# A change to a kernel

A Trainium2 kernel in raw Bass. Each change is traced through the code before it is run; then its result is given, and at the end why.

## The inputs

The reference program's inputs, by name, type and shape:

~~~text
x: float32 [128, 64, 128]
adj: float32 [64, 64]
L0_gnn_W1: float32 [128, 128]
L0_gnn_b1: float32 [128]
L0_gnn_W2: float32 [128, 128]
L0_gnn_b2: float32 [128]
L0_ffn_Wg: float32 [128, 8]
L0_ffn_bg: float32 [8]
L0_ffn_W1: float32 [8, 128, 512]
L0_ffn_b1: float32 [8, 512]
L0_ffn_W2: float32 [8, 512, 128]
L0_ffn_b2: float32 [8, 128]
L1_gnn_Wg0: float32 [128, 128]
L1_gnn_bg0: float32 [128]
L1_gnn_Wg1: float32 [128, 128]
L1_gnn_bg1: float32 [128]
L1_gnn_Wih: float32 [4, 512, 128]
L1_gnn_Whh: float32 [4, 512, 128]
L1_gnn_bih: float32 [4, 512]
L1_gnn_bhh: float32 [4, 512]
L1_ffn_W1: float32 [128, 512]
L1_ffn_b1: float32 [512]
L1_ffn_Wg: float32 [512, 8]
L1_ffn_bg: float32 [8]
L1_ffn_Wd: float32 [8, 512, 128]
L1_ffn_bd: float32 [8, 128]
~~~

## The kernel

This version passes the check below. Parts that the changes do not touch are left out, as marked.

~~~python
from contextlib import ExitStack
import concourse.bass as bass
from concourse import mybir
F32 = mybir.dt.float32
I32 = mybir.dt.int32
BF16 = mybir.dt.bfloat16
ALU = mybir.AluOpType
ACT = mybir.ActivationFunctionType
AX = mybir.AxisListType
ds = bass.ds
P = 128
N = 64
D = 128
B = 128
TILES = B * N // P
GT = 4
GROUPS = TILES // GT
GC = GT * P
HID = 512
C = HID // P
E = 8
EPS = 1e-5
SKIPS = 4
# ... lines 24 to 30 stand in the diff
BIAS_ROWS = SKIPS * GATES + E * C + C + 1
STEPS = N - 2
HALF = N // 2
# ... lines 34 to 40 left out
AHEAD = 8
TINY = 1e-30
NUDGE = 1e-15
HUGE = 1e12
STRETCH = 4.0
# ... lines 46 to 51 stand in the diff
    def __init__(self, eng, sem):
        self.eng, self.sem, self.n = eng, sem, 0
# ... lines 54 to 57 left out
    def put(self, ins):
        ins.then_inc(self.sem, 1)
        self.n += 1
        return self.n
    def need(self, n):
        if n:
            self.eng.wait_ge(self.sem, n)
    def reset(self):
        if self.n:
            self.eng.wait_ge(self.sem, self.n)
            self.eng.sem_inc(self.sem, -self.n)
        self.n = 0
def sweep(eng, step, last=GROUPS):
# ... lines 71 to 83 left out
        def sb(name, shape, dtype=F32):
            return own.enter_context(nc.sbuf_tensor("h_" + name, shape, dtype))
        def col(name, rows=P):
            return sb(name, [rows, 1])[:, :]
        pivot, minus = sb("pivot", [P, P]), sb("minus", [P, N])
        M = sb("M", [N, P])
# ... lines 90 to 92 left out
        half_B, root = sb("half_B", [P, N]), sb("root", [P, N])
        deg, scale, offd = sb("deg", [P, N]), sb("scale", [P, N]), sb("offd", [N, N])
# ... lines 95 to 105 left out
        both, upper_half, lower_half = (sb(n, [P, P], BF16) for n in ("both", "upper_half", "lower_half"))
        swap, below = sb("swap", [P, P]), sb("below", [P, P])
        diag2, coup2, need = sb("diag2", [P, HALF]), sb("coup2", [P, HALF]), sb("need", [P, N])
# ... lines 109 to 119 left out
        rows, rows2 = sb("rows", [BIAS_ROWS, P]), sb("rows2", [SKIPS * GATES, P])
        ps, ident, ones, BDU, BDUT, BDAT = k.ps, k.ident, k.ones, k.BDU, k.BDUT, k.BDAT
# ... lines 122 to 131 left out
        ch, s_load = k.ch, k.s_load
        block = own.enter_context(nc.Block())
# ... lines 134 to 191 left out
            def normalized(g, tiles):
                if g >= 2:
                    pool.wait_ge(s_tokens, g - 1)
                for j in range(tiles):
                    n = g * GT + j
                    last = pool.tensor_scalar(k.ZB[g % 2][:, j * P:(j + 1) * P], k.X[:, n, :], k.mean[:, n:n + 1],
                                              k.rstd[:, n:n + 1], ALU.subtract, ALU.mult)
                last.then_inc(s_z, 1)
# ... lines 200 to 289 left out
            def normalized(g):
                if g >= 2:
                    act.wait_ge(s_tokens, g - 1)
                for j in range(GT // 2, GT):
                    n = g * GT + j
                    last = act.activation(k.ZB[g % 2][:, j * P:(j + 1) * P], k.X[:, n, :], ACT.Identity,
                                          bias=k.vb[:, n:n + 1], scale=k.rstd[:, n:n + 1])
                last.then_inc(s_za, 1)
# ... lines 298 to 662 left out
        last = dve.bn_stats(k.st6[:, ds(g * GT + j, 1), :].rearrange("p a s -> p (a s)"),
                            k.X[:, ds(g * GT + j, 1), :].rearrange("p a d -> p (a d)"))
    last.then_inc(s_stats, 1)
def norm_scale(dve, k, link, s_std, s_std_done):
    me, ve, mo, vo = k.st6[:, :, 1], k.st6[:, :, 2], k.st6[:, :, 4], k.st6[:, :, 5]
# ... lines 668 to 671 left out
    link(dve.scalar_tensor_tensor(out=k.va[:, :], in0=k.va[:, :], scalar=0.25, in1=k.vb[:, :],
                                  op0=ALU.mult, op1=ALU.add))
# ... lines 674 to 687 left out
        last = dve.tensor_scalar(k.ZB[u][:, j * P:(j + 1) * P],
                                 k.X[:, ds(g * GT + j, 1), :].rearrange("p a d -> p (a d)"),
                                 k.mean[:, ds(g * GT + j, 1)], k.rstd[:, ds(g * GT + j, 1)],
                                 ALU.subtract, ALU.mult)
# ... lines 692 to 699 left out
    s_stats, mixed, h_ready, dn_done, o_ready, back_done, added = (
        sem("a_" + n) for n in "stats mixed h dn o back added".split())
# ... lines 702 to 705 left out
        block = own.enter_context(nc.Block())
# ... lines 707 to 726 left out
        def _(act):
            for g in range(GROUPS):
                u = g % 2
                act.wait_ge(mixed, g + 1)
                if g >= 2:
                    act.wait_ge(dn_done, g - 1)
                act.activation(HT[u][:, :], MIX[u][:, :], ACT.Relu, bias=k.b_g0up[:, :]).then_inc(h_ready, 1)
# ... lines 734 to 759 left out
    link(dve.tensor_reduce(out=m, in_=scores, axis=AX.X, op=ALU.max))
# ... lines 761 to 763 left out
    link(dve.tensor_reduce(out=top, in_=t, axis=AX.X, op=ALU.max))
    link(dve.tensor_tensor(out, t, top[:, :, None].to_broadcast([P, tiles, E]), ALU.is_equal))
def rows_of_tiles(dram):
    return dram.rearrange("(t p) d -> p t d", p=P)
# ... lines 768 to 779 left out
    z_ready, turned, turned_sb, logits, logits_sb, s_ex, s_exd = (
        sem("b_z"), sem("b_turned"), sem("b_turned_sb"), sem("b_logits"), sem("b_logits_sb"),
        sem("b_ex"), sem("b_exd"))
    kept = [sem(f"b_kept{u}") for u in range(2)]
    TR, GA = [k.ps[0], k.ps[1]], [k.ps[2], k.ps[3]]
# ... lines 785 to 789 left out
        block = own.enter_context(nc.Block())
        @block.sync
        def _(sp):
            keep_normalized(sp, k, z, z_ready, kept)
# ... lines 794 to 859 left out
def gate1(nc, k, sem, z):
    s_std, s_std_done, z_ready, turned, turned_sb, up, gelu, scores, scores_sb, logits, logits_sb, s_ex, s_exd = (
        sem(f"j_{n}") for n in "std std_done z turned turned_sb up gelu scores scores_sb logits logits_sb ex exd".split())
    kept = [sem(f"j_kept{u}") for u in range(2)]
    TR, UP, SC, GA = k.ps[0:2], k.ps[2:6], k.ps[6], k.ps[7]
    with ExitStack() as own:
        H = [own.enter_context(nc.sbuf_tensor(f"j_H{u}", [P, C, GC], F32)) for u in range(2)]
# ... lines 867 to 870 left out
        block = own.enter_context(nc.Block())
        @block.sync
        def _(sp):
            keep_normalized(sp, k, z, z_ready, kept)
# ... lines 875 to 961 left out
def route(nc, k, sem, tag, choices, slots, block):
    marks, counted, oh_ready, ab_ready, oh_used, listed, placed = (
        sem(f"{tag}_{n}") for n in "marks counted oh ab used listed placed".split())
    n = len(choices)
    cols_, tiles = slots // P, slots // block
    most = B * N // block
    RANK, TOT, LIST, SEATS = k.ps[0], k.ps[1], k.ps[2], k.ps[3]
    s_kept = sem(f"{tag}_kept")
    DEEP = 4
    with ExitStack() as own:
        def mine(name, shape, dtype=F32):
            return own.enter_context(nc.sbuf_tensor(f"{tag}_{name}", shape, dtype))
        M, tot, S, slot, prod = (mine(x, [P, E, TILES]) for x in ("M", "tot", "S", "slot", "prod"))
        ones = mine("ones", [P, E * TILES])
        cnt, nb, end, off = (mine(x, [P, E]) for x in ("cnt", "nb", "end", "off"))
        fill, steps = mine("fill", [P, E, most]), mine("steps", [P, most])
        te, ef = mine("te", [1, tiles, E]), mine("ef", [1, tiles])
        pos = mine("pos", [P, TILES])
        part = mine("part", [P, TILES], I32)
        before_lo = [mine(f"before_lo{c}", [P, TILES]) for c in range(n)]
        hi = [mine(f"hi{c}", [P, TILES]) for c in range(n)]
        above = [mine(f"above{b}", [P, P]) for b in range(DEEP)]
        summed = mine("summed", [P, cols_])
        ohh = [mine(f"ohh{b}", [P, cols_]) for b in range(DEEP)]
        zero = mine("zero", [P, cols_])
        program = own.enter_context(nc.Block())
# ... lines 988 to 990 left out
            def by_expert(buf):
                return buf[:, :, :].rearrange("p t e -> p e t")
# ... lines 993 to 1048 left out
        def _(act):
            act.wait_ge(placed, 1)
            with act.Fori(0, TILES * n // DEEP) as i:
                for b in range(DEEP):
                    t, c = i * (DEEP // n) + b // n, b % n
                    act.wait_ge(oh_used, i * DEEP + (b + 1))
                    act.activation(above[b][:, :], k.irow[:, 0:P], ACT.Sign,
                                   bias=before_lo[c][:, ds(t, 1)]).then_inc(ab_ready, 1)
        @program.tensor
        def _(pe):
            pe.wait_ge(marks, 1)
            pe.matmul(RANK[:, :], k.upper[:, :], M[:, :, :].rearrange("p e t -> p (e t)"), start=True, stop=True)
            pe.matmul(TOT[:, :], k.ones[:, :], M[:, :, :].rearrange("p e t -> p (e t)"),
                      start=True, stop=True).then_inc(counted, 1)
            pe.matmul(LIST[:, 0:cols_], k.ident[:, :], zero[:, :], start=True, stop=False)
            with pe.Fori(0, TILES * n // DEEP) as i:
                for b in range(DEEP):
                    pe.wait_ge(oh_ready, i * DEEP + (b + 1))
                    pe.wait_ge(ab_ready, i * DEEP + (b + 1))
                    pe.matmul(LIST[:, 0:cols_], above[b][:, :], ohh[b][:, :], start=False, stop=False).then_inc(oh_used, 1)
# ... lines 1069 to 1074 stand in the diff
    fetched, stored = ([sem(f"{tag}_{n}{u}") for u in range(2)] for n in ("fetched", "stored"))
    TR, UP, Y = k.ps[0:2], [k.ps[2:4], k.ps[4:6]], k.ps[6:8]
    NT, HALVES = slots // SLOT_TILE, SLOT_TILE // P
    yt = rows_of_tiles(y)
    with ExitStack() as own:
        def mine(name, shape, dtype=F32):
            return [own.enter_context(nc.sbuf_tensor(f"{tag}_{name}{u}", shape, dtype)) for u in range(2)]
        idx = [mine(f"idx{h}_", [P, 1], I32) for h in range(HALVES)]
        Z, ZT, ys = mine("Z", [P, HALVES, P]), mine("ZT", [P, SLOT_TILE]), mine("ys", [P, HALVES, D])
        H = mine("H", [P, C, SLOT_TILE])
        w1, b1 = mine("w1", [P, HID]), mine("b1", [P, C])
        block = own.enter_context(nc.Block())
# ... lines 1087 to 1136 left out
            def turn_out(t, u):
                act.wait_ge(turned, t + 1)
                act.activation(ZT[u][:, :], TR[u][:, 0:SLOT_TILE], ACT.Copy).then_inc(turned_sb, 1)
# ... lines 1140 to 1155 left out
        def _(pe):
            def turn(t, u, r):
                pe.wait_ge(fetched[u], (r + 1) * (16 * HALVES))
                if not (isinstance(t, int) and t < 2):
                    pe.wait_ge(turned_sb, t - 1)
                for h in range(HALVES):
                    last = pe.transpose(TR[u][:, h * P:(h + 1) * P], Z[u][:, h, :], k.ident[:, :])
                last.then_inc(turned, 1)
            def step(t, u, r):
# ... lines 1165 to 1180 left out
                if not first:
# ... lines 1182 to 1192 left out
                    last.then_inc(dn, 1)
            sweep(pe, step, NT)
        @block.sync
        def _(sp):
            def step(t, u, r):
                if isinstance(t, int) and t == NT:
                    return
                sp.wait_ge(y_ready, t + 1)
                sp.dma_start(yt[:, ds(t * HALVES, HALVES), :], ys[u][:, :, :]).then_inc(stored[u], 16)
# ... lines 1202 to 1207 stand in the diff
        if n >= FETCHES:
            pool.wait_ge(used, n + 1 - FETCHES)
        for f in range(2):
            t, c = tile_of(n, f)
            pool.indirect_dma_start(Y[b][f][:, :], None, y,
                                    bass.IndirectOffsetOnAxis(ap=k.seat[c][:, t:t + 1], axis=0)
                                    ).then_inc(fetched[b], 16)
def combine1(nc, k, sem, y, out_tok):
    used, s_out = (sem(f"v_{n}") for n in "used out".split())
    fetched = [sem(f"v_fetched{b}") for b in range(FETCHES)]
    STEPS_ = TILES // 2
    with ExitStack() as own:
        Y = [[own.enter_context(nc.sbuf_tensor(f"v_Y{u}{f}", [P, D], F32)) for f in range(2)] for u in range(FETCHES)]
        block = own.enter_context(nc.Block())
        @block.gpsimd
        def _(pool):
            fetch_rows(pool, k, y, Y, fetched, used, lambda s, f: (s * 2 + f, 0), STEPS_)
        @block.vector
        def _(dve):
            with dve.Fori(0, STEPS_ // FETCHES) as i:
                for b in range(FETCHES):
                    dve.wait_ge(fetched[b], i * 32 + 32)
                    for f in range(2):
                        t = i * (2 * FETCHES) + (2 * b + f)
                        xt = k.X[:, ds(t, 1), :].rearrange("p a d -> p (a d)")
                        last = dve.scalar_tensor_tensor(out=xt, in0=Y[b][f][:, :], scalar=k.W1[:, ds(t, 1)],
                                                        in1=xt, op0=ALU.mult, op1=ALU.add)
                    last.then_inc(used, 1)
        @block.sync
        def _(sp):
            with sp.Fori(0, STEPS_) as s:
                sp.wait_ge(used, s + 1)
                sp.dma_start(out_tok[:, ds(s * 2, 2), :], k.X[:, ds(s * 2, 2), :]).then_inc(s_out, 16)
            sp.wait_ge(s_out, 16 * STEPS_)
def inverse_root(dve, link, k, v, out, bits, half, t):
    link(dve.tensor_scalar(bits.bitcast(I32), v.bitcast(I32), 1, None, ALU.logical_shift_right))
    link.put(dve.tensor_scalar(half, v, -0.5, None, ALU.mult))
    link(dve.tensor_scalar(out.bitcast(I32), bits.bitcast(I32), -1.0, SEED, ALU.mult, ALU.add))
    for _ in range(3):
        link(dve.tensor_tensor(t, out, half, ALU.mult))
        link(dve.tensor_tensor(t, t, out, ALU.mult))
        link(dve.scalar_tensor_tensor(out=out, in0=t, scalar=1.5, in1=out, op0=ALU.add, op1=ALU.mult))
def gnn1(nc, k, sem, y):
# ... lines 1251 to 1256 stand in the diff
    with ExitStack() as own:
        def pair(name):
            return [own.enter_context(nc.sbuf_tensor(f"d_{name}{u}", [P, GC], F32)) for u in range(2)]
# ... lines 1260 to 1307 stand in the diff
                if g >= 2:
                    dve.wait_ge(mix2, g - 1)
                tt_(O[u][:, :].rearrange("p (t d) -> p t d", d=D), DN[:, :].rearrange("p (t d) -> p t d", d=D),
# ... lines 1311 to 1391 stand in the diff
                        c = slice(j * P, (j + 1) * P)
                        last = pe.matmul(MIX[u][:, c], k.ZB[u][:, c], k.BDAT[:, :], start=True, stop=True)
                    last.then_inc(mixed, 1)
# ... lines 1395 to 1402 left out
                if g < GROUPS:
# ... lines 1404 to 1406 left out
                    pe.matmul(UP[:, :], k.w_g1[:, 0, :], k.ZS[u][:, :], start=True, stop=False)
                    pe.matmul(UP[:, :], k.b_g1a[:, :], k.adjsum[:, :], start=False, stop=True).then_inc(up, 1)
# ... lines 1409 to 1418 stand in the diff
                        pe.wait_ge(o_ready, g)
                    for j in range(GT):
                        c = slice(j * P, (j + 1) * P)
                        last = pe.matmul(DN[:, c], HT[u][:, c], k.w_g1[:, 1, :], start=True, stop=True)
                    last.then_inc(dn, 1)
# ... lines 1424 to 1427 left out
def lstm(nc, k, sem):
    fed, gated, cell, tanh_c, hid = sem("e_fed"), sem("e_gated"), sem("e_cell"), sem("e_tanhc"), sem("e_hid")
# ... lines 1430 to 1432 left out
        gi, gf, gg, go, cs, tcs, hs = (own_sb(n) for n in ("gi", "gf", "gg", "go", "cs", "tc", "hs"))
        tmp = own_sb("tmp")
        gates = [gi, gf, gg, go]
        block = own.enter_context(nc.Block())
# ... lines 1437 to 1519 left out
    copied, turned, added, s_stats = sem("f_copied"), sem("f_turned"), sem("f_added"), sem("f_stats")
    with nc.Block() as block:
        @block.scalar
        def _(act):
            def step(g, u, r):
                if isinstance(g, int) and g == GROUPS:
                    return
                if not (isinstance(g, int) and g < 2):
                    act.wait_ge(turned, g - 1)
                act.activation(k.ZS[u][:, :].rearrange("h (b t) -> h b t", t=N),
                               sequences(k.BIG, g).rearrange("h t b -> h b t"), ACT.Copy).then_inc(copied, 1)
            sweep(act, step)
# ... lines 1532 to 1559 left out
def gnn_ffn_kernel(nc, x, adj, g0_W1, g0_b1, g0_W2, g0_b2, f0_Wg, f0_bg, f0_W1, f0_b1, f0_W2, f0_b2,
# ... lines 1561 to 1563 left out
    with ExitStack() as ctx:
        def sb(name, shape, dtype=F32):
            return ctx.enter_context(nc.sbuf_tensor(name, shape, dtype))
        def sem(name):
            return ctx.enter_context(nc.semaphore(name))
        ps = [ctx.enter_context(nc.psum_tensor(f"ps{i}", [P, GC], F32)) for i in range(8)]
        X = sb("X", [P, TILES, D])
        BIG = sb("BIG", [P, B * N])
        k = Shared()
        k.ps, k.X, k.BIG = ps, X, BIG
# ... lines 1574 to 1580 stand in the diff
        k.w_dn1 = sb("w_dn1", [P, E, C, D])
        k.w_ihT = sb("w_ihT", [P, SKIPS * GATES, P])
        k.w_hhT = sb("w_hhT", [P, SKIPS * GATES, P])
        k.bias_cols = sb("bias_cols", [P, BIAS_ROWS])
        k.b_lstm = k.bias_cols[:, 0:SKIPS * GATES]
        k.b_up0 = k.bias_cols[:, SKIPS * GATES:SKIPS * GATES + E * C]
# ... lines 1587 to 1593 left out
        k.b_dn0 = sb("b_dn0", [P, E, D])
        k.b_dn1 = sb("b_dn1", [P, E, D])
        k.ident = sb("ident", [P, P])
        k.ones = sb("ones", [P, P])
# ... lines 1598 to 1601 left out
        k.ga, k.gb, k.gm, k.gs = (sb(n, [P, GT]) for n in ("ga", "gb", "gm", "gs"))
        k.irow = sb("irow", [P, IROW])
        k.token = sb("token", [P, TILES])
        k.upper = sb("upper", [P, P])
        k.jump = sb("jump", [P, P])
        k.prio = sb("prio", [P, E])
        k.LG = sb("LG", [P, TILES, E])
        k.K1, k.K2 = sb("K1", [P, TILES, E]), sb("K2", [P, TILES, E])
# ... lines 1610 to 1616 stand in the diff
        k.ZS = [sb(f"ZS{u}", [P, GC]) for u in range(2)]
        A = sb("A", [N, P])
# ... lines 1619 to 1628 stand in the diff
                (k.b_gate1[:, :], everywhere(f1_bg))]
        rest += [(k.w_dn0[:, e, :, :], f0_W2[e].rearrange("(c p) d -> p c d", p=P)) for e in range(E)]
        rest += [(k.w_dn1[:, e, :, :], f1_Wd[e].rearrange("(c p) d -> p c d", p=P)) for e in range(E)]
        rest += [(buf[:, :, :].rearrange("p e d -> p (e d)"), everywhere(b.rearrange("e d -> (e d)")))
                 for buf, b in ((k.b_dn0, f0_b2), (k.b_dn1, f1_bd))]
# ... lines 1634 to 1643 left out
        early = []
        def early_sem(name):
            early.append(nc.alloc_semaphore(name=name))
            return early[-1]
        spectrum(nc, k, early_sem, A, {"adj": adj, "rows": rows_of, "raw": raw_of, "rest": rest}, x_tok)
# ... lines 1649 to 1660 stand in the diff
        gate1(nc, k, sem, z1)
        route(nc, k, sem, "t", [k.K1], SLOTS1, P)
        experts(nc, k, sem, "g", z1, y1, SLOTS1, k.w_up1, None, k.w_dn1, k.b_up1, k.b_dn1)
# ... lines 1664 to 1669 left out
def kernel(**inputs):
# ... lines 1671 to 1676 left out
    for name in _INS:
        a = _np.ascontiguousarray(inputs[name])
        arrays[f"in_{name}_dram"] = a
        args.append(nc.dram_tensor(f"in_{name}_dram", a.shape, _mybir.dt.from_np(a.dtype), kind="ExternalInput").ap())
    for i, (shape, dtype) in enumerate(_OUTS):
        dt = _mybir.dt.from_np(_np.dtype(dtype))
        args.append(nc.dram_tensor(f"out_{i}_dram", shape, dt, kind="ExternalOutput").ap())
# ... lines 1684 to 1686 left out
~~~

## The check

Each version is built for the chip and then run in the instruction-level simulator with its race detector on. The run must end, and the outputs must be finite and agree with the reference within bounds. A version can fail by a data race, a semaphore race, a deadlock, NaN or inf, wrong values, a read of memory that it has not written, or a refusal by the build. The simulator fills memory that was never written with NaN and refuses most reads of bytes that still belong to an earlier tile. The race detector takes semaphore waits and drains, with what follows from them, as order. Queue order serves between TensorE's matmuls and transposes, except in the row-tile case below; on another engine it does not order a compute instruction's write after an earlier compute instruction's read, whatever the distance. It also counts as data races, when nothing orders them, two engines on one PSUM bank and 32-partition quadrant, reads included; two matmuls from different row tiles of one tiling mode into one bank and quadrant; and two Pool instructions in which different Q7 cores both read or both write the same 16 partitions, the cores being counted from each operand's start partition. A wait on an engine's compute instruction covers its earlier compute instructions. Most reads of SBUF or PSUM bytes last written under another tensor's name are refused, padding included.

## Change 1, to the kernel above

~~~diff
--- before.py
+++ after.py
@@ -24,7 +24,10 @@
 GATES = 4
 FETCHES = GT
 SLOT_TILE = 2 * P
-SLOTS0 = (2 * B * N + E * (SLOT_TILE - 1)) // SLOT_TILE * SLOT_TILE
+SHARES = 2
+SHARE = TILES // SHARES
+REGION = -(-((2 * SHARE * P + E * (P - 1)) // P * P) // SLOT_TILE) * SLOT_TILE // P
+SLOTS0 = SHARES * REGION * P
 SLOTS1 = -(-((B * N + E * (P - 1)) // P * P) // SLOT_TILE) * SLOT_TILE
 CONSTS = 11 + E
 IROW = max(SLOTS0 // P, P)
@@ -46,6 +49,10 @@
 NOW = STEPS // 2
 EARLY = (PASSES - 1) * (len(LEAVES) - 2)
 AT_ROOT = GROUPS - 1
+Z_RING, Z_SEMS = 64, 8
+Z_FIRST = 112
+Y_RING = 6
+LAG = 40
 class Shared:
     pass
 class Chain:
@@ -1069,6 +1076,130 @@
             pe.matmul(LIST[:, 0:cols_], k.ident[:, :], zero[:, :], start=False, stop=True).then_inc(listed, 1)
             pe.wait_ge(s_kept, 1)
             pe.matmul(SEATS[:, 0:cols_], k.jump[:, :], summed[:, :], start=True, stop=True).then_inc(listed, 1)
+def route_shares(nc, k, sem):
+    marks, counted, oh_ready, ab_ready, oh_used, listed, placed = (
+        sem(f"r_{n}") for n in "marks counted oh ab used listed placed".split())
+    choices = [k.K1, k.K2]
+    n = len(choices)
+    cols_ = SLOTS0 // P
+    most = SHARE
+    S_E = SHARES * E
+    RANK, TOT, LIST, SEATS = k.ps[0], k.ps[1], k.ps[2], k.ps[3]
+    s_kept = sem("r_kept")
+    DEEP = 4
+    TURNS = SHARE * n // DEEP
+    with ExitStack() as own:
+        def mine(name, shape, dtype=F32):
+            return own.enter_context(nc.sbuf_tensor(f"r_{name}", shape, dtype))
+        M, tot, S, slot, prod = (mine(x, [P, S_E, SHARE]) for x in ("M", "tot", "S", "slot", "prod"))
+        ones = mine("ones", [P, E * TILES])
+        cnt, nb, end, off = (mine(x, [P, S_E]) for x in ("cnt", "nb", "end", "off"))
+        fill, steps = mine("fill", [P, S_E, most]), mine("steps", [P, most])
+        te, ef = mine("te", [1, cols_, E]), mine("ef", [1, cols_])
+        pos = mine("pos", [P, TILES])
+        part = mine("part", [P, TILES], I32)
+        before_lo = [mine(f"before_lo{c}", [P, TILES]) for c in range(n)]
+        hi = [mine(f"hi{c}", [P, TILES]) for c in range(n)]
+        above = [mine(f"above{b}", [P, P]) for b in range(DEEP)]
+        summed = mine("summed", [P, cols_])
+        ohh = [mine(f"ohh{b}", [P, REGION]) for b in range(DEEP)]
+        zero = mine("zero", [P, cols_])
+        program = own.enter_context(nc.Block())
+        @program.vector
+        def _(dve):
+            link = Chain(dve, k.ch)
+            def by_expert(buf):
+                return buf[:, :, :].rearrange("p (h t) e -> p h e t", t=SHARE)
+            def by_share(buf):
+                return buf[:, :, :].rearrange("p (h e) t -> p h e t", e=E)
+            link(dve.memset(zero[:, :], 0.0))
+            for h in range(SHARES):
+                last = dve.tensor_tensor(by_share(M)[:, h], by_expert(choices[0])[:, h], by_expert(choices[1])[:, h], ALU.add)
+            last.then_inc(marks, 1)
+            link(dve.memset(ones[:, :], 1.0))
+            link(dve.tensor_scalar(steps[:, :], k.irow[:, 0:most], float(P), None, ALU.mult))
+            dve.wait_ge(counted, 1)
+            flat = "p e t -> p (e t)"
+            link(dve.tensor_copy(tot[:, :, :].rearrange(flat), TOT[:, :]))
+            link(dve.tensor_tensor_scan(S[:, :, :].rearrange(flat), ones[:, :], tot[:, :, :].rearrange(flat), 0.0,
+                                        ALU.mult, ALU.add))
+            link(dve.tensor_copy(cnt[:, 0:1], S[:, 0, SHARE - 1:SHARE]))
+            link(dve.tensor_tensor(cnt[:, 1:S_E], S[:, 1:S_E, SHARE - 1], S[:, 0:S_E - 1, SHARE - 1], ALU.subtract))
+            link(dve.tensor_tensor(fill[:, :, :], cnt[:, :, None].to_broadcast([P, S_E, most]),
+                                   steps[:, None, :].to_broadcast([P, S_E, most]), ALU.is_gt))
+            link(dve.tensor_reduce(out=nb[:, :], in_=fill[:, :, :], axis=AX.X, op=ALU.add))
+            for h in range(SHARES):
+                of = slice(h * E, (h + 1) * E)
+                link(dve.tensor_tensor_scan(end[:, of], ones[:, 0:E], nb[:, of], float(h * REGION), ALU.mult, ALU.add))
+            link(dve.tensor_tensor(off[:, :], end[:, :], nb[:, :], ALU.subtract))
+            link(dve.scalar_tensor_tensor(out=off[:, :], in0=off[:, :], scalar=float(P), in1=cnt[:, :],
+                                          op0=ALU.mult, op1=ALU.add))
+            link(dve.tensor_tensor(off[:, :], off[:, :], S[:, :, SHARE - 1], ALU.subtract))
+            link(dve.tensor_tensor(S[:, :, :], S[:, :, :], tot[:, :, :], ALU.subtract))
+            link(dve.tensor_tensor(slot[:, :, :], S[:, :, :], RANK[:, :].rearrange("p (e t) -> p e t", t=SHARE),
+                                   ALU.add))
+            link(dve.tensor_tensor(slot[:, :, :], slot[:, :, :], off[:, :, None].to_broadcast([P, S_E, SHARE]), ALU.add))
+            for c in range(n):
+                for h in range(SHARES):
+                    link(dve.tensor_tensor(by_share(prod)[:, h], by_share(slot)[:, h], by_expert(choices[c])[:, h], ALU.mult))
+                link(dve.tensor_reduce(out=pos[:, :].rearrange("p (h t) -> p h t", t=SHARE),
+                                       in_=by_share(prod).rearrange("p h e t -> p h t e"), axis=AX.X, op=ALU.add))
+                link(dve.tensor_copy(k.seat[c][:, :], pos[:, :]))
+                link(dve.tensor_scalar(part[:, :], k.seat[c][:, :], P - 1, None, ALU.bitwise_and))
+                link(dve.tensor_scalar(before_lo[c][:, :], part[:, :], -1.0, 0.5, ALU.mult, ALU.add))
+                link(dve.tensor_scalar(part[:, :], k.seat[c][:, :], P.bit_length() - 1, None,
+                                       ALU.logical_shift_right))
+                link(dve.tensor_copy(hi[c][:, :], part[:, :]))
+                link(dve.tensor_scalar(k.seat[c][:, SHARE:], pos[:, SHARE:], float(-REGION * P), None, ALU.add))
+            for h in range(SHARES):
+                of = slice(h * REGION, (h + 1) * REGION)
+                link(dve.tensor_tensor(te[:, of, :], k.irow[0:1, of, None].to_broadcast([1, REGION, E]),
+                                       end[0:1, None, h * E:(h + 1) * E].to_broadcast([1, REGION, E]), ALU.is_ge))
+            link(dve.tensor_reduce(out=ef[:, :], in_=te[:, :, :], axis=AX.X, op=ALU.add))
+            link(dve.tensor_scalar(ef[:, :], ef[:, :], float(E - 1), None, ALU.min))
+            link(dve.tensor_copy(k.expert[:, :], ef[:, :]))
+            link.reset()
+            dve.sem_inc(placed, 1)
+            dve.sem_inc(oh_used, DEEP)
+            for h in range(SHARES):
+                with dve.Fori(0, TURNS) as i:
+                    for b in range(DEEP):
+                        t, c = i * (DEEP // n) + (h * SHARE + b // n), b % n
+                        dve.wait_ge(oh_used, i * DEEP + (h * TURNS * DEEP + b + 1))
+                        dve.tensor_scalar(ohh[b][:, :], k.irow[:, h * REGION:(h + 1) * REGION], hi[c][:, ds(t, 1)],
+                                          k.token[:, ds(t, 1)], ALU.is_equal, ALU.mult).then_inc(oh_ready, 1)
+            dve.wait_ge(listed, 1)
+            dve.tensor_copy(summed[:, :], LIST[:, 0:cols_]).then_inc(s_kept, 1)
+            dve.wait_ge(listed, 2)
+            link(dve.tensor_copy(k.sitter[:, 0:cols_], SEATS[:, 0:cols_]))
+            link.reset()
+        @program.scalar
+        def _(act):
+            act.wait_ge(placed, 1)
+            for h in range(SHARES):
+                with act.Fori(0, TURNS) as i:
+                    for b in range(DEEP):
+                        t, c = i * (DEEP // n) + (h * SHARE + b // n), b % n
+                        act.wait_ge(oh_used, i * DEEP + (h * TURNS * DEEP + b + 1))
+                        act.activation(above[b][:, :], k.irow[:, 0:P], ACT.Sign,
+                                       bias=before_lo[c][:, ds(t, 1)]).then_inc(ab_ready, 1)
+        @program.tensor
+        def _(pe):
+            pe.wait_ge(marks, 1)
+            pe.matmul(RANK[:, :], k.upper[:, :], M[:, :, :].rearrange("p e t -> p (e t)"), start=True, stop=True)
+            pe.matmul(TOT[:, :], k.ones[:, :], M[:, :, :].rearrange("p e t -> p (e t)"),
+                      start=True, stop=True).then_inc(counted, 1)
+            pe.matmul(LIST[:, 0:cols_], k.ident[:, :], zero[:, :], start=True, stop=False)
+            for h in range(SHARES):
+                with pe.Fori(0, TURNS) as i:
+                    for b in range(DEEP):
+                        pe.wait_ge(oh_ready, i * DEEP + (h * TURNS * DEEP + b + 1))
+                        pe.wait_ge(ab_ready, i * DEEP + (h * TURNS * DEEP + b + 1))
+                        pe.matmul(LIST[:, h * REGION:(h + 1) * REGION], above[b][:, :], ohh[b][:, :],
+                                  start=False, stop=False).then_inc(oh_used, 1)
+            pe.matmul(LIST[:, 0:cols_], k.ident[:, :], zero[:, :], start=False, stop=True).then_inc(listed, 1)
+            pe.wait_ge(s_kept, 1)
+            pe.matmul(SEATS[:, 0:cols_], k.jump[:, :], summed[:, :], start=True, stop=True).then_inc(listed, 1)
 def experts(nc, k, sem, tag, z, y, slots, w_up_all, w_up, w_dn, b_up, b_dn):
     w_ready, turned, turned_sb, up, gelu, dn, y_ready, copied = (
         sem(f"{tag}_{n}") for n in "w turned turned_sb up gelu dn y copied".split())
@@ -1202,6 +1333,188 @@
             sweep(sp, step, NT)
             sp.wait_ge(stored[0], 16 * ((NT + 1) // 2))
             sp.wait_ge(stored[1], 16 * (NT // 2))
+def scale_of(dve, link, k, r, bits, half, root):
+    tt_, ts_, stt = dve.tensor_tensor, dve.tensor_scalar, dve.scalar_tensor_tensor
+    a, b, m = k.va[:, r], k.vb[:, r], k.mean[:, r]
+    me, ve, mo, vo = (k.st6[:, r, n] for n in (1, 2, 4, 5))
+    link.need(link.n)
+    got_even = link.put(tt_(a, me, mo, ALU.subtract))
+    got_both = link.put(tt_(b, ve, vo, ALU.add))
+    link.put(tt_(m, me, mo, ALU.add))
+    link.need(got_both)
+    got_sum = link.put(ts_(b, b, 1.0 / D, EPS, ALU.mult, ALU.add))
+    link.need(got_even)
+    link(tt_(a, a, a, ALU.mult))
+    link.need(got_sum)
+    link(stt(out=a, in0=a, scalar=0.25, in1=b, op0=ALU.mult, op1=ALU.add))
+    inverse_root(dve, link, k, a, k.rstd[:, r], bits, half, root)
+    return stt(out=k.mean[:, r], in0=m, scalar=-0.5, in1=k.rstd[:, r], op0=ALU.mult, op1=ALU.mult)
+def combined(dve, link, k, n, rows):
+    link(dve.scalar_tensor_tensor(out=k.X[:, n, :], in0=rows[0][:, :], scalar=k.W1[:, n:n + 1], in1=k.X[:, n, :],
+                                  op0=ALU.mult, op1=ALU.add))
+    return dve.scalar_tensor_tensor(out=k.X[:, n, :], in0=rows[1][:, :], scalar=k.W2[:, n:n + 1], in1=k.X[:, n, :],
+                                    op0=ALU.mult, op1=ALU.add)
+def experts_in(nc, k, sem, z, y, w_up):
+    b_ready, turned, turned_sb, up, gelu, dn, y_ready, used = (
+        sem("c_" + n) for n in "b turned turned_sb up gelu dn y used".split())
+    z_in = [sem(f"c_z{b}") for b in range(Z_SEMS)]
+    y_in = [sem(f"c_y{b}") for b in range(Y_RING)]
+    w_in = [sem(f"c_w{b}") for b in range(3)]
+    stored = [sem(f"c_stored{u}") for u in range(2)]
+    TR, UP, Y = k.ps[0:2], [k.ps[2:4], k.ps[4:6]], k.ps[6:8]
+    HALVES = SLOT_TILE // P
+    NT, PER = SLOTS0 // SLOT_TILE, C * HALVES
+    FIRST = NT // SHARES
+    yt = [rows_of_tiles(of) for of in y]
+    with ExitStack() as own:
+        def mine(name, shape, count=2):
+            return [own.enter_context(nc.sbuf_tensor(f"c_{name}{u}", shape, F32)) for u in range(count)]
+        ZT, ys, H = mine("ZT", [P, SLOT_TILE]), mine("ys", [P, HALVES, D]), mine("H", [P, C, SLOT_TILE])
+        w1 = [mine(f"w1_{b}_", [P, HID]) for b in range(3)]
+        b1 = [mine(f"b1_{b}_", [P, C]) for b in range(2)]
+        rows = [mine(f"rows{b}_", [P, D]) for b in range(Y_RING)]
+        block = own.enter_context(nc.Block())
+        def seats(n):
+            return k.BIG[:, n % Z_RING * P:(n % Z_RING + 1) * P]
+        @block.gpsimd
+        def _(pool):
+            def fetch(n):
+                if n >= Z_RING:
+                    pool.wait_ge(turned, (n - Z_RING) // HALVES + 1)
+                if n >= Z_SEMS:
+                    pool.wait_ge(z_in[n % Z_SEMS], 16 * (n // Z_SEMS))
+                pool.indirect_dma_start(seats(n), None, z, bass.IndirectOffsetOnAxis(ap=k.sitter[:, n:n + 1], axis=0)
+                                        ).then_inc(z_in[n % Z_SEMS], 16)
+            for n in range(Z_FIRST):
+                fetch(n)
+            for u in range(2):
+                pool.wait_ge(stored[u], 16 * (FIRST // 2))
+            for m in range(SHARE):
+                if m >= Y_RING:
+                    pool.wait_ge(used, m + 1 - Y_RING)
+                for c in range(2):
+                    pool.indirect_dma_start(rows[m % Y_RING][c][:, :], None, y[0],
+                                            bass.IndirectOffsetOnAxis(ap=k.seat[c][:, m:m + 1], axis=0)
+                                            ).then_inc(y_in[m % Y_RING], 16)
+                if Z_FIRST + m < NT * HALVES:
+                    fetch(Z_FIRST + m)
+        @block.sync
+        def _(sp):
+            def weights(t):
+                if t >= 3:
+                    sp.wait_ge(up, (t - 2) * PER)
+                for h in range(HALVES):
+                    e = sp.value_load(k.expert[0:1, t * HALVES + h:t * HALVES + h + 1], min_val=0, max_val=E - 1)
+                    sp.dma_start(w1[t % 3][h][:, :], w_up[ds(e, 1), :, :].rearrange("a d h -> (a d) h")).then_inc(w_in[t % 3], 16)
+            def store(t):
+                sp.wait_ge(y_ready, t + 1)
+                sp.dma_start(yt[t // FIRST][:, t % FIRST * HALVES:(t % FIRST + 1) * HALVES, :], ys[t % 2][:, :, :]).then_inc(stored[t % 2], 16)
+            weights(0)
+            weights(1)
+            for t in range(NT):
+                if t + 2 < NT:
+                    weights(t + 2)
+                if t >= 1:
+                    store(t - 1)
+            store(NT - 1)
+            for u in range(2):
+                sp.wait_ge(stored[u], 16 * (NT // 2))
+        @block.vector
+        def _(dve):
+            link = Chain(dve, k.ch)
+            b2 = k.b_dn0[:, :, :].rearrange("p e d -> p (e d)")
+            es = {}
+            def biases(t):
+                es[t] = [dve.value_load(k.expert[0:1, t * HALVES + h:t * HALVES + h + 1], min_val=0, max_val=E - 1)
+                         for h in range(HALVES)]
+                if t >= 2:
+                    dve.wait_ge(gelu, (t - 1) * PER)
+                for h in range(HALVES):
+                    last = dve.tensor_copy(b1[t % 2][h][:, :], k.b_up0[:, ds(es[t][h] * C, C)])
+                last.then_inc(b_ready, 1)
+            def bias_out(t):
+                dve.wait_ge(dn, t + 1)
+                if t >= 2:
+                    dve.wait_ge(stored[t % 2], 16 * (t // 2))
+                for h in range(HALVES):
+                    last = dve.tensor_tensor(ys[t % 2][:, h, :], Y[t % 2][:, h * D:(h + 1) * D],
+                                             b2[:, ds(es[t][h] * D, D)], ALU.add)
+                last.then_inc(y_ready, 1)
+            def combine(m):
+                dve.wait_ge(y_in[m % Y_RING], 32 * (m // Y_RING + 1))
+                combined(dve, link, k, m, rows[m % Y_RING]).then_inc(used, 1)
+            def stats(m):
+                dve.wait_ge(used, m + 1)
+                link.put(dve.bn_stats(k.st6[:, m, :], k.X[:, m, :]))
+            biases(0)
+            for t in range(NT + 1):
+                if t + 1 < NT:
+                    biases(t + 1)
+                if t >= 1:
+                    bias_out(t - 1)
+                if 0 <= t - LAG < SHARE:
+                    combine(t - LAG)
+                if 0 <= t - LAG - 1 < SHARE:
+                    stats(t - LAG - 1)
+            link.reset()
+        @block.scalar
+        def _(act):
+            def turn_out(t):
+                act.wait_ge(turned, t + 1)
+                act.activation(ZT[t % 2][:, :], TR[t % 2][:, 0:SLOT_TILE], ACT.Copy).then_inc(turned_sb, 1)
+            turn_out(0)
+            for t in range(NT):
+                u = t % 2
+                act.wait_ge(b_ready, t + 1)
+                if t >= 2:
+                    act.wait_ge(dn, t - 1)
+                for c in range(C):
+                    if c % 2 == 0:
+                        act.wait_ge(up, t * PER + (c + 2) * HALVES)
+                    for h in range(HALVES):
+                        act.activation(H[u][:, c, h * P:(h + 1) * P],
+                                       UP[u][c // 2][:, c % 2 * SLOT_TILE + h * P:c % 2 * SLOT_TILE + (h + 1) * P],
+                                       ACT.Gelu, bias=b1[u][h][:, c:c + 1]).then_inc(gelu, 1)
+                if t + 1 < NT:
+                    turn_out(t + 1)
+        @block.tensor
+        def _(pe):
+            w2 = k.w_dn0[:, :, :, :].rearrange("p e c d -> p (e c d)")
+            def turn(t):
+                for h in range(HALVES):
+                    n = t * HALVES + h
+                    pe.wait_ge(z_in[n % Z_SEMS], 16 * (n // Z_SEMS + 1))
+                if t >= 2:
+                    pe.wait_ge(turned_sb, t - 1)
+                for h in range(HALVES):
+                    last = pe.transpose(TR[t % 2][:, h * P:(h + 1) * P], seats(t * HALVES + h), k.ident[:, :])
+                last.then_inc(turned, 1)
+            turn(0)
+            for t in range(NT + 1):
+                u = t % 2
+                if t < NT:
+                    pe.wait_ge(turned_sb, t + 1)
+                    pe.wait_ge(w_in[t % 3], 16 * HALVES * (t // 3 + 1))
+                    if t >= 2:
+                        pe.wait_ge(gelu, (t - 1) * PER)
+                    for c in range(C):
+                        for h in range(HALVES):
+                            pe.matmul(UP[u][c // 2][:, c % 2 * SLOT_TILE + h * P:c % 2 * SLOT_TILE + (h + 1) * P],
+                                      w1[t % 3][h][:, c * P:(c + 1) * P], ZT[u][:, h * P:(h + 1) * P],
+                                      start=True, stop=True).then_inc(up, 1)
+                if t + 1 < NT:
+                    turn(t + 1)
+                if t >= 1:
+                    es = [pe.value_load(k.expert[0:1, (t - 1) * HALVES + h:(t - 1) * HALVES + h + 1], min_val=0, max_val=E - 1)
+                          for h in range(HALVES)]
+                    pe.wait_ge(gelu, t * PER)
+                    if t >= 3:
+                        pe.wait_ge(y_ready, t - 2)
+                    for h in range(HALVES):
+                        for c in range(C):
+                            last = pe.matmul(Y[1 - u][:, h * D:(h + 1) * D], H[1 - u][:, c, h * P:(h + 1) * P],
+                                             w2[:, ds(es[h] * (C * D) + c * D, D)], start=(c == 0), stop=(c == C - 1))
+                    last.then_inc(dn, 1)
 def fetch_rows(pool, k, y, Y, fetched, used, tile_of, turns):
     for n in range(turns):
         b = n % FETCHES
@@ -1251,6 +1564,7 @@
     (scaled, z_ready, mixed, mixed_sb, up, h_ready, dn, o_ready, mix2, h2, used, fed, gated, cell, tanh_c, hid) = (
         sem("d_" + n) for n in
         "scaled z mixed mixed_sb up h dn o mix2 h2 used fed gated cell tanhc hid".split())
+    early = GROUPS // SHARES
     fetched = [sem(f"d_fetched{b}") for b in range(AHEAD)]
     MIX, UP, DN, MIX2, GATE = [k.ps[0], k.ps[7]], k.ps[1], k.ps[2], k.ps[3], k.ps[4:7]
     USED = [0, 2, 3]
@@ -1260,48 +1574,32 @@
         Y = [[own.enter_context(nc.sbuf_tensor(f"d_Y{b}{f}", [P, D], F32)) for f in range(2)] for b in range(AHEAD)]
         O, HT, HS, gi, gg, go, cs, tcs = (pair(n) for n in "O H HS gi gg go cs tc".split())
         gates = {0: gi, 2: gg, 3: go}
-        bits, half, root = (own.enter_context(nc.sbuf_tensor(f"d_{n}", [P, GT], F32)) for n in ("bits", "half", "root"))
+        bits, half, root = (own.enter_context(nc.sbuf_tensor(f"d_{n}", [P, SHARE], F32)) for n in ("bits", "half", "root"))
         block = own.enter_context(nc.Block())
         @block.gpsimd
         def _(pool):
-            for n in range(TILES):
-                b = n % AHEAD
-                if n >= AHEAD:
-                    pool.wait_ge(used, n + 1 - AHEAD)
+            for m in range(TILES - SHARE):
+                b, n = m % AHEAD, SHARE + m
+                if m >= AHEAD:
+                    pool.wait_ge(used, m + 1 - AHEAD)
                 for f in range(2):
-                    pool.indirect_dma_start(Y[b][f][:, :], None, y,
+                    pool.indirect_dma_start(Y[b][f][:, :], None, y[1],
                                             bass.IndirectOffsetOnAxis(ap=k.seat[f][:, n:n + 1], axis=0)
                                             ).then_inc(fetched[b], 16)
         @block.vector
         def _(dve):
             link = Chain(dve, k.ch)
             tt_, ts_, stt = dve.tensor_tensor, dve.tensor_scalar, dve.scalar_tensor_tensor
-            def combine(n):
-                b = n % AHEAD
-                dve.wait_ge(fetched[b], 32 * (n // AHEAD + 1))
-                link(stt(out=k.X[:, n, :], in0=Y[b][0][:, :], scalar=k.W1[:, n:n + 1], in1=k.X[:, n, :],
-                         op0=ALU.mult, op1=ALU.add))
-                stt(out=k.X[:, n, :], in0=Y[b][1][:, :], scalar=k.W2[:, n:n + 1], in1=k.X[:, n, :],
-                    op0=ALU.mult, op1=ALU.add).then_inc(used, 1)
-            def stats(n):
-                dve.wait_ge(used, n + 1)
-                link.put(dve.bn_stats(k.st6[:, n, :], k.X[:, n, :]))
-            def scale(g):
-                r = slice(g * GT, (g + 1) * GT)
-                me, ve, mo, vo = (k.st6[:, r, n] for n in (1, 2, 4, 5))
-                link.need(link.n)
-                got_even = link.put(tt_(k.ga[:, :], me, mo, ALU.subtract))
-                got_both = link.put(tt_(k.gb[:, :], ve, vo, ALU.add))
-                link.put(tt_(k.gm[:, :], me, mo, ALU.add))
-                link.need(got_both)
-                got_sum = link.put(ts_(k.gb[:, :], k.gb[:, :], 1.0 / D, EPS, ALU.mult, ALU.add))
-                link.need(got_even)
-                link(tt_(k.ga[:, :], k.ga[:, :], k.ga[:, :], ALU.mult))
-                link.need(got_sum)
-                link(stt(out=k.ga[:, :], in0=k.ga[:, :], scalar=0.25, in1=k.gb[:, :], op0=ALU.mult, op1=ALU.add))
-                inverse_root(dve, link, k, k.ga[:, :], k.rstd[:, r], bits[:, :], half[:, :], root[:, :])
-                stt(out=k.mean[:, r], in0=k.gm[:, :], scalar=-0.5, in1=k.rstd[:, r],
-                    op0=ALU.mult, op1=ALU.mult).then_inc(scaled, 1)
+            def combine(m):
+                b = m % AHEAD
+                dve.wait_ge(fetched[b], 32 * (m // AHEAD + 1))
+                combined(dve, link, k, SHARE + m, Y[b]).then_inc(used, 1)
+            def stats(m):
+                dve.wait_ge(used, m + 1)
+                link.put(dve.bn_stats(k.st6[:, SHARE + m, :], k.X[:, SHARE + m, :]))
+            def scale(first, groups):
+                t, w = first * GT, groups * GT
+                scale_of(dve, link, k, slice(t, t + w), bits[:, 0:w], half[:, 0:w], root[:, 0:w]).then_inc(scaled, groups)
             def add_bias(g):
                 u = g % 2
                 dve.wait_ge(dn, g + 1)
@@ -1311,81 +1609,97 @@
                     k.b_g1b[:, None, :].to_broadcast([P, GT, D]), ALU.add).then_inc(o_ready, 1)
             def new_cell(g):
                 u = g % 2
-                dve.wait_ge(gated, g + 1)
+                dve.wait_ge(gated, g * 3 + 2)
                 if g >= 2:
                     dve.wait_ge(tanh_c, g - 1)
                 tt_(cs[u][:, :], gi[u][:, :], gg[u][:, :], ALU.mult).then_inc(cell, 1)
             def new_state(g):
                 u = g % 2
+                dve.wait_ge(gated, g * 3 + 3)
                 dve.wait_ge(tanh_c, g + 1)
                 tt_(sequences(k.BIG, g).rearrange("h t b -> h b t"), go[u][:, :].rearrange("h (b t) -> h b t", t=N),
                     tcs[u][:, :].rearrange("h (b t) -> h b t", t=N), ALU.mult).then_inc(hid, 1)
+            scale(0, early)
+            done, scaled_to = 0, early
             for g in range(GROUPS + 3):
-                for j in range(GT):
-                    if g < GROUPS:
-                        combine(g * GT + j)
-                        stats(g * GT + j)
+                for j in range(3):
+                    if g >= 2 and done < TILES - SHARE:
+                        combine(done)
+                        stats(done)
+                        done += 1
                     if j == 0 and g >= 3:
                         new_state(g - 3)
-                if g < GROUPS:
-                    scale(g)
                 if 1 <= g <= GROUPS:
                     add_bias(g - 1)
+                if scaled_to < GROUPS and done >= (scaled_to + 2 - early) * GT:
+                    scale(scaled_to, 2)
+                    scaled_to += 2
                 if 2 <= g <= GROUPS + 1:
                     new_cell(g - 2)
             link.reset()
             dve.wait_ge(hid, GROUPS)
         @block.scalar
         def _(act):
-            def normalized(g):
+            def normalized(g, tiles):
                 u = g % 2
-                act.wait_ge(scaled, g + 1)
-                if g >= 2:
-                    act.wait_ge(mixed, g - 1)
-                for j in range(GT):
+                for j in tiles:
                     n = g * GT + j
                     last = act.activation(k.ZB[u][:, j * P:(j + 1) * P], k.X[:, n, :], ACT.Identity,
                                           bias=k.mean[:, n:n + 1], scale=k.rstd[:, n:n + 1])
                 last.then_inc(z_ready, 1)
-            def gate(g):
-                u = g % 2
-                act.wait_ge(fed, g + 1)
+            def gate(g, n):
+                act.wait_ge(fed, g * 3 + n + 1)
+                j = USED[n]
+                act.activation(gates[j][g % 2][:, :], GATE[n][:, :], ACT.Tanh if j == 2 else ACT.Sigmoid,
+                               bias=k.b_lstm[:, j:j + 1]).then_inc(gated, 1)
+            def new_tanh(g):
+                act.wait_ge(cell, g + 1)
                 if g >= 2:
                     act.wait_ge(hid, g - 1)
-                for n, j in enumerate(USED):
-                    last = act.activation(gates[j][u][:, :], GATE[n][:, :], ACT.Tanh if j == 2 else ACT.Sigmoid,
-                                          bias=k.b_lstm[:, j:j + 1])
-                last.then_inc(gated, 1)
-            normalized(0)
-            for g in range(GROUPS + 1):
+                act.activation(tcs[g % 2][:, :], cs[g % 2][:, :], ACT.Tanh).then_inc(tanh_c, 1)
+            act.wait_ge(scaled, 2)
+            normalized(0, range(GT))
+            normalized(1, range(GT))
+            for g in range(GROUPS + 2):
                 u = g % 2
                 if g < GROUPS:
                     act.wait_ge(mixed, g + 1)
                     if g >= 2:
                         act.wait_ge(up, g - 1)
                     act.activation(k.ZS[u][:, :], MIX[u][:, :], ACT.Copy).then_inc(mixed_sb, 1)
-                if g >= 1:
+                if 1 <= g <= GROUPS:
                     act.wait_ge(mix2, g)
                     if g >= 3:
-                        act.wait_ge(fed, g - 2)
+                        act.wait_ge(fed, (g - 2) * 3)
                     act.activation(HS[1 - u][:, :], MIX2[:, :], ACT.Relu).then_inc(h2, 1)
+                if g >= 2:
+                    new_tanh(g - 2)
+                ahead = g + 2 < GROUPS
+                if ahead:
+                    act.wait_ge(scaled, g + 3)
+                    normalized(g + 2, range(2))
                 if g < GROUPS:
                     act.wait_ge(up, g + 1)
                     if g >= 2:
                         act.wait_ge(dn, g - 1)
                     act.activation(HT[u][:, :], UP[:, :], ACT.Relu).then_inc(h_ready, 1)
-                if g < GROUPS - 1:
-                    normalized(g + 1)
-                if g >= 1:
-                    gate(g - 1)
-                    act.wait_ge(cell, g)
-                    act.activation(tcs[1 - u][:, :], cs[1 - u][:, :], ACT.Tanh).then_inc(tanh_c, 1)
+                if 1 <= g <= GROUPS:
+                    if g >= 3:
+                        act.wait_ge(hid, g - 2)
+                    gate(g - 1, 0)
+                if ahead:
+                    normalized(g + 2, range(2, 3))
+                if 1 <= g <= GROUPS:
+                    gate(g - 1, 1)
+                    gate(g - 1, 2)
+                if ahead:
+                    normalized(g + 2, range(3, 4))
         @block.tensor
         def _(pe):
             for g in range(GROUPS + 1):
                 u = g % 2
                 if g < GROUPS:
-                    pe.wait_ge(z_ready, g + 1)
+                    pe.wait_ge(z_ready, g + 1 if g < 2 else 2 + 3 * (g - 1))
                     if g >= 2:
                         pe.wait_ge(mixed_sb, g - 1)
                     for j in range(GT):
@@ -1409,10 +1723,9 @@
                 if g >= 1:
                     pe.wait_ge(h2, g)
                     if g >= 2:
-                        pe.wait_ge(gated, g - 1)
+                        pe.wait_ge(gated, (g - 1) * 3)
                     for n, j in enumerate(USED):
-                        last = pe.matmul(GATE[n][:, :], k.w_ihT[:, j, :], HS[1 - u][:, :], start=True, stop=True)
-                    last.then_inc(fed, 1)
+                        pe.matmul(GATE[n][:, :], k.w_ihT[:, j, :], HS[1 - u][:, :], start=True, stop=True).then_inc(fed, 1)
                 if g < GROUPS:
                     pe.wait_ge(h_ready, g + 1)
                     if g >= 1:
@@ -1574,7 +1887,6 @@
         k.w_g0 = sb("w_g0", [P, 2, D])
         k.w_g1 = sb("w_g1", [P, 2, D])
         k.w_gate0 = sb("w_gate0", [P, E])
-        k.w_up0 = sb("w_up0", [P, E, HID])
         k.w_dn0 = sb("w_dn0", [P, E, C, D])
         k.w_up1 = sb("w_up1", [P, HID])
         k.w_gate1 = sb("w_gate1", [P, C, P // C])
@@ -1610,7 +1922,7 @@
         k.W1, k.W2 = sb("W1", [P, TILES]), sb("W2", [P, TILES])
         k.seat = [sb(f"seat{u}", [P, TILES], I32) for u in range(2)]
         k.sitter = sb("sitter", [P, SLOTS0 // P], I32)
-        k.expert = sb("expert", [1, max(SLOTS0 // SLOT_TILE, SLOTS1 // P)], I32)
+        k.expert = sb("expert", [1, SLOTS0 // P], I32)
         k.st6 = sb("st6", [P, TILES, 6])
         k.mean, k.rstd, k.va, k.vb = (sb(n, [P, TILES]) for n in ("mean", "rstd", "va", "vb"))
         k.ZB = [sb(f"ZB{u}", [P, GC]) for u in range(2)]
@@ -1619,10 +1931,8 @@
         k.s_load, k.ch = sem("s_load"), sem("ch")
         def everywhere(v):
             return v.rearrange("(o d) -> o d", o=1).to_broadcast([P, v.shape[0]])
-        up0 = f0_W1.rearrange("e d h -> d e h")
         rest = [(k.w_g0[:, 0, :], g0_W1), (k.w_g0[:, 1, :], g0_W2), (k.b_g0dn[:, :], everywhere(g0_b2)),
                 (k.w_gate0[:, :], f0_Wg), (k.b_gate0[:, :], everywhere(f0_bg)),
-                (k.w_up0[:, :, :], up0),
                 (k.w_g1[:, 0, :], g1_W0), (k.w_g1[:, 1, :], g1_W1),
                 (k.b_g1a[:, :], g1_b0.rearrange("(o d) -> o d", o=1)), (k.b_g1b[:, :], everywhere(g1_b1)),
                 (k.w_up1[:, :], f1_W1), (k.w_gate1[:, :, 0:E], f1_Wg.rearrange("(c p) e -> p c e", p=P)),
@@ -1649,12 +1959,12 @@
         nc.clear_and_free_semaphores(early)
         nc.all_engine_barrier()
         z0, z1 = (nc.dram_tensor(f"z{u}", (B * N, D), F32, kind="Internal").ap() for u in range(2))
-        y0 = nc.dram_tensor("y0", (SLOTS0, D), F32, kind="Internal").ap()
+        y0 = [nc.dram_tensor(f"y0{h}", (REGION * P, D), F32, kind="Internal").ap() for h in range(SHARES)]
         y1 = nc.dram_tensor("y1", (SLOTS1, D), F32, kind="Internal").ap()
         layer_gnn0(nc, k, sem)
         gate0(nc, k, sem, z0)
-        route(nc, k, sem, "r", [k.K1, k.K2], SLOTS0, SLOT_TILE)
-        experts(nc, k, sem, "c", z0, y0, SLOTS0, None, k.w_up0, k.w_dn0, k.b_up0, k.b_dn0)
+        route_shares(nc, k, sem)
+        experts_in(nc, k, sem, z0, y0, f0_W1)
         gnn1(nc, k, sem, y0)
         lstm(nc, k, sem)
         add_back(nc, k, sem)
~~~

### Trace

1. Hunks in order.
- Constants: SHARE=32; REGION: (8192+1016)//128*128=9088, rounded up to 9216, gives 72; SLOTS0=18432; IROW=144.
- Z_RING 64, Z_SEMS 8, Z_FIRST 112, Y_RING 6, LAG 40.
- `route_shares`: banks ps0–3, `k.seat`, `k.sitter`, `k.expert`.
- `scale_of`, `combined`, `experts_in`: `k.BIG` as a seat ring, `w1`, `rows`, `y[0]`, `k.X`, `k.st6`.
- `gnn1`: `early`=8, wider `bits`, gathers from `y[1]`, new counts on `scaled`, `z_ready`, `fed`, `gated`.
- Main: `w_up0` removed, `k.expert` 144 wide, `y0` split in two, new calls.

2. Routing arithmetic. Do slots stay inside their region? `end` scans from `h * REGION`; `off = (end-nb)*P + cnt - S_last` cancels the global prefix in `S`. A share holds 8192 choices in at most 71 blocks, below 72. One expert gets at most 4096 per share, 32 blocks, equal to `most`. RANK and TOT take 16×32=512 columns, one bank each. `hi` and `before_lo` come from the global seat; only afterwards is `k.seat[c][:, SHARE:]` rewritten as `pos - 9216`, with `link` ordering it behind the shift that reads it. `y[1]` indices lie in 0..9215.

3. Listing loop. TURNS=16. The waits on `oh_used` run 1..64 for h=0 and 65..128 for h=1, against 4 preset plus one per matmul, so buffer b is rewritten only after its matmul. `zero` is written before the instruction carrying `marks`. LIST opens with `start=True` over all 144 columns, and the Trainium skill, "PSUM — Partial Sum Buffer", states that later matmuls add where the bit is set; the 72-column matmuls therefore accumulate. The lines that fill `k.irow`, `k.jump` and `k.token` are left out.

4. Seat ring. NT=72, PER=8, FIRST=36. `fetch(64)` overwrites seat 0 after `turned>=1`; `fetch(143)` overwrites seat 79's slot after `turned>=40`, tile 39. Can a later gather fill PE's `z_in` wait? `fetch(n)` first waits `16*(n//8)` on its own semaphore, so one DMA is in flight per semaphore. 112+32=144 fetches cover every seat.

5. Expert pipeline, buffer by buffer.
- `w1[t%3]`: `up >= (t-2)*8` is the end of tile t-3, which itself waited for the full `w_in` count.
- UP: ACT waits `up` 8t+4 (bank 0 complete) and then 8t+8, while PE moves to the other bank; PE rewrites after `gelu >= (t-1)*8`.
- `b1`: the same `gelu` wait on DVE. `H`: `dn >= t-1`.
- `ZT[(t+1)%2]`: `turn_out(t+1)` follows ACT's wait on `up` 8t+8, past tile t-1's reads.
- TR: `turned_sb >= t-1`. Y: `y_ready >= t-2` frees tile t-3's bank; the two h groups run one after the other.
- `ys`: `stored[t%2] >= 16*(t//2)`.
Each reuse has its wait.

6. Reading `y[0]` during the stores. Pool waits 288 on both `stored`. Can store 36 contribute early? It needs `y_ready>=37`, and `bias_out(36)` waited `stored[0]>=288` first. So 288 means tiles 0..35, all of `y[0]`. Later stores go to `y[1]`, a separate tensor. `rows[m%6]` is refilled after `used >= m-5`, and `y_in` is waited at the full 32 per round.

7. Deadlock in `experts_in`? `combine(0)` at t=40 needs store 35, which SP issues at t=36 after `up>=288`; seats through 111 are fetched without `used`. Tile 71 needs m=31, hence `used>=26`, `combine(25)` at DVE trip 65. That trip needs `dn>=65`, PE trip 65, whose `turn(66)` needs m=21, `combine(15)` at trip 55. The chain runs backwards in t. `combine` spans t=40..71 and `stats` 41..72, inside `range(73)`, so `st6[0:32]` is complete. `stats` reads `X` after `used >= m+1`.

8. `scale_of`. `m` now aliases `k.mean[:, r]`. Its `link.put` is covered by the later linked instructions, and the last `stt` is in place on the same elements. `bits`, `half`, `root` are reused only after linked reads; the unlinked last instruction touches `mean` and `rstd` alone. ACT reads other columns meanwhile. `then_inc(scaled, groups)` steps by 8 or 2; the Trainium skill, "Trainium Kernel Development and Optimization", gives 1 as the compute increment, so this stays an open risk at the build.

9. `gnn1` scale timing. `done`=3(g-1), capped at 32. Thresholds 8, 16, 24, 32 fire at g=4, 7, 9, 12, giving `scaled` 10, 12, 14, 16, each over tiles already combined. ACT trip g waits g+3: trips 6, 8, 10, 12 need DVE trips 4, 7, 9, 12. The tight case is 12. Before that scale, DVE needs `tanh_c>=10` (ACT trip 11), `gated>=30` (trip 10) and `dn>=12` (PE trip 11, fed by ACT trip 11). ACT trip 12's `new_tanh(10)` needs `new_cell(10)`, which follows the scale and needs `gated>=32` from trip 11. No cycle forms. ACT ends at g=17 with `new_tanh(15)`; DVE ends at 18 with `new_state(15)`.

10. Removed waits in `gnn1`. `normalized` lost `mixed >= g-1`; `normalized(g+2)` writes `ZB[u]` in trip g after `act.wait_ge(mixed, g + 1)`, which covers it. `z_ready` counts 1, 2, then three per group: group 2 ends at 5, group 15 at 44, matching `2 + 3*(g-1)`. `gate` lost its `hid` wait; `hid >= g-2` precedes `gate(g-1, 0)` and is `new_state(g-3)`, later on DVE than `new_cell(g-3)`, so `gi`, `gg`, `go` are free. GATE banks ps4–6 are read after `fed` 3g+n+1, each a bank PE has finished, and rewritten after `gated >= (g-1)*3`. `HS` waits `fed >= (g-2)*3`; `tcs` waits `hid >= g-1`; `cs` waits `tanh_c >= g-1`. PE's MIX2 and UP waits are left out and unchanged.

11. Space and resources. `w_up0` frees 16 KiB throughout. `experts_in` holds about 30 KiB against 18 KiB before, a net fall; `te` grows by 2.3 KiB. Semaphores grow from 12 to 27 in this stage. The unrolled loops issue 144 `value_load` calls on each of SP, DVE and PE, and `es` keeps DVE's; on register limits here the Trainium skill does not say. The wait on `s_load` for the shortened `rest` is left out.

12. Weighing. The printed lines show no race, cycle or index fault. The riskiest new access is Pool's gather from `y[0]` while stores continue, closed by `pool.wait_ge(stored[u], 16 * (FIRST // 2))` together with `bias_out`'s wait on `stored`. What remains is possible only: a build refusal over registers or the increments above 1, then a fault in left-out lines. The version is expected to pass.

Verdict before the run: it passes the check (chance of passing: 66 in 100).

### Result

The version passed the check. It also gave the right result on a Trainium2 chip.

## Why change 1 passed

A near version failed with a data race:

~~~text
PsumBankConflict: PSUM bank conflict (core 0): Activation READ(ps2) and the earlier PE WRITE(ps2) both use PSUM bank 2, partitions 0-31, and nothing orders them: the earlier instruction is PE instruction #842 and engine Activation is only synchronized with PE instructions through #839.
Prior Instruction I-15892 :  PE Matmult out=[dt.float32@ps2_set+384:[[512, 128], [1, 128]]] in=[dt.float32@c_ZT0_set+128:[[256, 128], [1, 128]], dt.float32@c_w1_0_1_set+128:[[512, 128], [1, 128]]] start_tensor_calc=True stop_tensor_calc=True tile_size=(128, 128) tile_position=(0, 0)  update:S[c_up]++1
[cut]
~~~

From that version to this one (the hunks that bear on the fault; 6 others are left out):

~~~diff
--- before.py
+++ after.py
@@ -1469,6 +1470,7 @@
                     act.wait_ge(dn, t - 1)
                 for c in range(C):
+                    if c % 2 == 0:
+                        act.wait_ge(up, t * PER + (c + 2) * HALVES)
                     for h in range(HALVES):
-                        act.wait_ge(up, t * PER + (c * HALVES + h + 1))
                         act.activation(H[u][:, c, h * P:(h + 1) * P],
                                        UP[u][c // 2][:, c % 2 * SLOT_TILE + h * P:c % 2 * SLOT_TILE + (h + 1) * P],
~~~

The tightest place is the shared `UP` bank in `experts_in`. One tile's eight matmuls fill two banks, four 128-column pieces each: `c` 0 and 1 go to `UP[u][0]`, `c` 2 and 3 to `UP[u][1]`. The deciding rule comes from the Trainium skill, "PSUM — Partial Sum Buffer": two engines on one bank and quadrant collide even at different addresses. The message applies the same rule.

The line `act.wait_ge(up, t * PER + (c + 2) * HALVES)`, taken when `c % 2 == 0`, waits for 8t+4 and then 8t+8. ScalarE therefore enters a bank only after all four of its matmuls have completed. PE returns to that bank only after `pe.wait_ge(gelu, (t - 1) * PER)`.

The near version waited per piece, for `t * PER + (c * HALVES + h + 1)`. The PE write in its message starts at `ps2_set+384` and reads `c_w1_0_1_set+128`, so c=1, h=1: column 256+128, the fourth matmul into `ps2`. ScalarE was synchronized only through #839, three instructions earlier; with no wait printed between the four matmuls, #839 is the first of them and #842 the fourth. The read is likely the c=0, h=0 Gelu; the message does not print it. The columns were disjoint but the bank was shared. That version's behaviour on a chip: not run.

The trace in hindsight. Step 5 decided it: "ACT waits `up` 8t+4 (bank 0 complete) and then 8t+8" is the wait the near version lacked. Step 12 ranked the `y[0]` gather as riskiest instead; its closure at 288 recounts correctly, but the printed failure lies at the `UP` bank. The pass settles the build doubts of steps 8 and 11: increments of 8 and 2 on `scaled`, and 144 `value_load` calls on each of three engines, were accepted. Steps 3, 10 and 11 rested on left-out lines (`k.irow`, `k.jump`, `k.token`, PE's MIX2 and UP waits, `s_load`) and said so.

To carry over. Where several matmuls, with no wait for the reader between them, write separate column ranges of one PSUM bank and quadrant and another engine reads them, map each piece to its bank and check that the reader's semaphore count covers the last of these matmuls into that bank, not only the piece being read.
